# A change to a kernel

A Trainium2 kernel in raw Bass. Each change is traced through the code before it is run; then its result is given, and at the end why.

## The inputs

From the reference program:

~~~python
kernel_name = 'mk_metaformer_d2_conv_nchw128_r4_c515b0'
~~~

The reference program's inputs, by name, type and shape:

~~~text
x: float32 [4, 32, 28, 28]
L0_conv_w_shift1: float32 [32, 32, 1, 1]
L0_conv_w_add1: float32 [32, 32, 1, 1]
L0_conv_bn1_gamma: float32 [32]
L0_conv_bn1_beta: float32 [32]
L0_conv_bn1_mean: float32 [32]
L0_conv_bn1_var: float32 [32]
L0_conv_w_shift2: float32 [32, 32, 3, 3]
L0_conv_w_add2: float32 [32, 32, 3, 3]
L0_conv_bn2_gamma: float32 [32]
L0_conv_bn2_beta: float32 [32]
L0_conv_bn2_mean: float32 [32]
L0_conv_bn2_var: float32 [32]
L0_ffn_ffn_w1: float32 [33, 19, 32, 128]
L0_ffn_ffn_b1: float32 [33, 19, 128]
L0_ffn_ffn_w2: float32 [33, 19, 128, 32]
L0_ffn_ffn_b2: float32 [33, 19, 32]
L0_ffn_wq: float32 [33, 19, 32, 32]
L0_ffn_wk: float32 [33, 19, 32, 32]
L0_ffn_wv: float32 [33, 19, 32, 32]
L0_ffn_wo: float32 [33, 19, 32, 32]
L0_ffn_attn_mask: bool [33, 19]
L0_ffn_ffn_mask: bool [33, 19]
L1_conv_w1: float32 [32, 32, 3, 3]
L1_conv_b1: float32 [32]
L1_conv_w2: float32 [32, 32, 3, 3]
L1_conv_b2: float32 [32]
L1_conv_s_in: float32 [1]
L1_conv_s_a1: float32 [1]
L1_conv_s_a2: float32 [1]
L1_ffn_sigma: float32 [16]
L1_ffn_phi: float32 [1024, 16]
L1_ffn_M_u: float32 [4, 3, 32, 32]
L1_ffn_M_phi_plus: float32 [4, 16, 32, 32]
L1_ffn_M_phi_minus: float32 [4, 16, 32, 32]
L1_ffn_log_weights: float32 [4]
L1_ffn_gumbel: float32 [4]
~~~

## The kernel

This version passes the check below. Parts that the changes do not touch are left out, as marked.

~~~python
from contextlib import ExitStack, contextmanager
import concourse.bass as bass
from concourse import mybir
F32 = mybir.dt.float32
BF16 = mybir.dt.bfloat16
I32 = mybir.dt.int32
U32 = mybir.dt.uint32
U8 = mybir.dt.uint8
ALU = mybir.AluOpType
ACT = mybir.ActivationFunctionType
AX = mybir.AxisListType
ds = bass.ds
P = 128
NIMG, C, SIDE = 4, 32, 28
T = SIDE * SIDE
QU = T // 4
HT = T // 2
HROWS = SIDE // 2
PS_ = SIDE + 2
PADF = 904
NB, NOPS, HID = 33, 19, 128
# ... lines 22 to 24 left out
QT, NQ = 112, 7
NK = 16
NPH = T // 2
LE, LO = NPH + 127, NPH + 128
MAGIC = 12582912.0
SCALE = float(C) ** -0.5
SEGS = [(0, 49, 3), (49, 98, 2), (98, 196, 1), (196, 392, 0)]
PC = dict(g=0, be=2, mu=4, va=6, cb=8, sc=10, lw=13, gu=17, sg=21, n=25)
_c, CC = 0, {}
for _n, _w in (("bones", 128), ("vsel", 32), ("spread", 512), ("eps5", 1), ("eps6", 1), ("head", 0), ("ident", 128), ("nident", 128), ("sel1", 256), ("sel2", 256), ("corr", 128),
               ("perm", 128), ("zero", 128), ("ones", 128), ("dsel", 128), ("dmask", 1),
               ("iota", 4), ("blk4", NB), ("opw", NOPS)):
# ... lines 37 to 72 stand in the diff
    with e.Fori(0, STEPS[0]):
        with e.If(e.snap(code, min_val=0, max_val=4 * NB + 7) > 0):
            with e.Fori(0, STEPS[1]):
                with e.If(e.snap(code, min_val=0, max_val=4 * NB + 7) > 0):
# ... lines 77 to 83 left out
def build(nc, x, par, con, ws1, wa1c, wa1r, ws2, wa2c, wa2r, amt, fmt, fwa, fwb, aw,
          cw1, cw2, phe, pho, mpp, mpm, mu, out):
    with ExitStack() as ctx:
        def sb(name, shape, dt=F32):
            return ctx.enter_context(nc.sbuf_tensor(name, shape, dt))
# ... lines 89 to 111 stand in the diff
        W1R = sb("W1R", [P, HID + 1]); W1B = sb("W1B", [P, 4, HID]); W2S = sb("W2S", [P, C + 1])
# ... lines 113 to 129 stand in the diff
            a = CC[name]
            return CON[0:rows, a:a + (w or P)]
        def par_(name, i=0, w=1):
            return PAR[:, PC[name] + i:PC[name] + i + w]
        def half(ap, h):
            return ap[:, h * HT:(h + 1) * HT]
        def quarter(ap, q):
            return ap[:, q * QU:(q + 1) * QU]
        def rows(ap, h, dh=0, dw=0):
            v = ap[:, 0:PS_ * PS_].rearrange("p (a b) -> p a b", a=PS_)
            return v[:, h * HROWS + dh:h * HROWS + dh + HROWS, dw:dw + SIDE]
        def bank(b, w=HT, rows_=slice(0, P)):
# ... lines 142 to 158 stand in the diff
            "wmx_part wmx_rows wmx_row wmx_bc q_sc q_chain cq_chain cq_done x2_ready q_xin cc_done cv_relu cv_q x3_ready "
            "wexp w_soft w_chain sg_ready d_chain d_ready ar_done ut_done ut_ready urv_ready u_done uev_act uev_dve mix_done y_ready stored"
        ).split()}
        ctx.enter_context(nc.allow_non_contiguous_dma("weights' rows are short"))
        block = ctx.enter_context(nc.Block())
# ... lines 164 to 176 stand in the diff
            sp.dma_start(MPM[:, :, :], mpm).then_inc(s["mst_in"], 16)
            for b in range(NIMG):
                sp.dma_start(MUR[32 * b:32 * b + 32, :, :], mu).then_inc(s["mst_in"], 16)
# ... lines 180 to 185 stand in the diff
            raw = sp.alloc_register("sp_raw")
            sp.load(raw, KINT[0:1, 0:1], bass_reorder=False)
            sp.reg_mov(code, sp.snap(raw) & (OPW - 1))
            chosen = sp.alloc_register("sp_chosen")
            sp.reg_mov(chosen, 1)
            with active_steps(sp, code) as c:
# ... lines 192 to 205 left out
                sp.sem_inc(s["sp_woke"], 1)
# ... lines 207 to 210 left out
            sp.dma_start(out, Y1[:, :]).then_inc(s["stored"], 16)
            sp.wait_ge(s["stored"], 16)
        @block.gpsimd
        def _(g):
            hd = CC["head"]
# ... lines 216 to 227 stand in the diff
                chain += 1
                ins.then_inc(s["d_chain"], 1)
                g.wait_ge(s["d_chain"], chain)
            g.wait_ge(s["mst_in"], 16 * 6)
# ... lines 232 to 251 left out
            g.wait_ge(s["cw_in"], 32)
            cq = 0
            def qlink(ins):
                nonlocal cq
                cq += 1
                ins.then_inc(s["cq_chain"], 1)
                g.wait_ge(s["cq_chain"], cq)
            for i, (src, dst) in enumerate(((CW1, CQ1), (CW2, CQ2))):
                qlink(g.tensor_scalar(src[:, :], src[:, :], QS[:, 2 + i:3 + i], -128.0, ALU.mult, ALU.max))
                qlink(g.tensor_scalar(src[:, :], src[:, :], 127.0, MAGIC, ALU.min, ALU.add))
                g.tensor_scalar(dst[:, :], src[:, :], -MAGIC, None, ALU.add).then_inc(s["cq_done"], 1)
# ... lines 263 to 280 stand in the diff
                for h in range(2):
                    a.wait_ge(s["ln_cent"], 2 * k + h + 1)
                    a.activation(half(SQ, h), half(XC, h), ACT.Square).then_inc(s["ln_sq"], 1)
# ... lines 284 to 330 stand in the diff
            norm(1, "eps5")
            a.wait_ge(s["decided"], 1)
# ... lines 333 to 395 left out
            for i in range(2):
                for h in range(2):
                    a.wait_ge(s["cc_done"], 2 * i + h + 1)
                    a.activation(half(SQ, h), bank(4 + h), ACT.Relu, bias=QS[:, 10 + i:11 + i],
                                 scale=QS[:, 8 + i:9 + i]).then_inc(s["cv_relu"], 1)
            norm(3, "eps5")
            a.wait_ge(s["zeroed"], 6)
            for h in range(2):
                a.wait_ge(s["ln_out"], 6 + h + 1)
                lo = h * HT
                a.activation(URV[:, 1024 - lo - HT:1024 - lo], UPZ[:, 2 + lo + HT - 1:2 + lo - 1:-1],
                             ACT.Copy).then_inc(s["urv_ready"], 1)
            a.wait_ge(s["ut_done"], 1)
            a.activation(UT[:, 0:4, :], PS[:, 4, 0:512].rearrange("p (i m) -> p i m", i=4), ACT.Copy).then_inc(s["ut_ready"], 1)
            for u in range(0, 64, 2):
                a.wait_ge(s["u_done"], u + 1)
                if u >= 8:
                    a.wait_ge(s["mix_done"], u // 4 - 1)
                a.activation(UEV[:, u % 8, :], bank(u % 6), ACT.Copy).then_inc(s["uev_act"], 1)
# ... lines 415 to 420 stand in the diff
                    v.tensor_tensor(half(XC, h), half(src, h), bank(h), ALU.subtract).then_inc(s["ln_cent"], 1)
                v.wait_ge(s["ln_sd"], k + 1)
                v.reciprocal(RSC[:, :], SDC[:, :]).then_inc(s["ln_rs"], 1)
                for h in range(2):
                    v.wait_ge(s["ln_bc"], 2 * k + h + 1)
                    v.tensor_tensor(dst(h), half(XC, h), bank(h), ALU.mult).then_inc(s["ln_out"], 1)
            nw = 0
            def wl(ins):
                nonlocal nw
                nw += 1
# ... lines 431 to 437 stand in the diff
            wl(v.tensor_scalar(WSM[:, 4:8], WSM[:, 0:4], WSM[:, 13:14], None, ALU.subtract))
            v.memset(WSM[:, 16:24], -1.0).then_inc(s["bn_chain"], 1)
            v.wait_ge(s["x_in"], 16)
# ... lines 441 to 478 stand in the diff
                nonlocal nk
                nk += 1
                ins.then_inc(s["key_chain"], 1)
# ... lines 482 to 509 left out
            v.wait_ge(s["cw_in"], 32)
            v.tensor_reduce(WMX[:, 0:1], CW1[:, :], AX.X, ALU.max, apply_absolute_value=True).then_inc(s["wmx_part"], 1)
            v.tensor_reduce(WMX[:, 1:2], CW2[:, :], AX.X, ALU.max, apply_absolute_value=True).then_inc(s["wmx_part"], 1)
            v.wait_ge(s["wexp"], 1)
            v.wait_ge(s["con_in"], 16)
            wl(v.reciprocal(WSM[:, 14:15], WSM[:, 12:13]))
            wl(v.tensor_scalar(WSM[:, 16:20], WSM[:, 8:12], WSM[:, 14:15], None, ALU.mult))
            wl(v.max(MX8[:, :], WSM[:, 16:24]))
            wl(v.max_index(WIX[:, :], MX8[:, :], WSM[:, 16:24]))
            wl(v.tensor_copy(WSM[:, 15:16], WIX[:, 0:1]))
# ... lines 520 to 572 stand in the diff
            norm(1, X1, lambda h: half(H, h))
            def decide(count):
                v.wait_ge(s["row_done"], count)
                row = PS[0:1, 6, 0:NOPS]
# ... lines 577 to 595 left out
            with active_steps(v, code) as c:
# ... lines 597 to 645 left out
                with v.If((c & 2) > 0):
# ... lines 647 to 652 left out
                    for u in range(1, 8, 2):
                        v.wait_ge(s["ffn_h1"], k * 8 + (u + 1))
                        v.tensor_scalar(HIDT[:, u, :], bank(u % 4), B1S, 0.0, ALU.add, ALU.max).then_inc(s["hid_dve"], 1)
                    v.wait_ge(s["ffn_out"], k * 2 + 2)
                    v.tensor_scalar(half(H, 1), bank(5), B2S, None, ALU.add).then_inc(s["ffn_h"], 1)
# ... lines 658 to 663 left out
                v.reg_mov(code, v.snap(code) & (OPW - 1))
            norm(2, X, lambda h: half(XN, h))
# ... lines 666 to 672 stand in the diff
                v.tensor_scalar(rows(XQP, h, 1, 1), grid(half(SD, h)), -MAGIC, None, ALU.add).then_inc(s["q_xin"], 1)
            for h in range(2):
                v.wait_ge(s["cv_relu"], h + 1)
                hold(half(SQ, h), QS[:, 5:6], 0.0, 255.0, half(XC, h))
                v.tensor_scalar(rows(HQP, h, 1, 1), grid(half(XC, h)), -MAGIC, None, ALU.add).then_inc(s["cv_q"], 1)
            for h in range(2):
# ... lines 679 to 681 left out
                v.scalar_tensor_tensor(half(X1, h), half(RS, h), par_("sc", 2), half(X, h), ALU.mult, ALU.add).then_inc(s["x3_ready"], 1)
# ... lines 683 to 698 left out
        def _(t):
            def mm(out_, lhsT, rhs, start=True, stop=True):
                return t.matmul(out_, lhsT, rhs, start=start, stop=stop, skip_group_check=True)
# ... lines 702 to 704 left out
            def spread(h, to):
                for q in (2 * h, 2 * h + 1):
                    last = mm(PS[:, to + h, QU * (q % 2):QU * (q % 2) + QU], con_("spread", 512)[:, P * q:P * q + P], RSC[:, :])
                return last
            def norm(k, src, ready=None):
# ... lines 710 to 716 left out
                for q in range(4):
                    t.wait_ge(s["ln_sq"], 2 * k + q // 2 + 1)
                    last = mm(PS[32 * q:32 * q + 32, 2, 0:QU], con_("vsel", C), quarter(SQ, q))
                last.then_inc(s["ln_var"], 1)
# ... lines 721 to 723 left out
                    spread(h, 0).then_inc(s["ln_bc"], 1)
            t.wait_ge(s["idle_src"], 1)
# ... lines 726 to 781 stand in the diff
                mm(PS[0:1, 6, 0:32], H[:, 0:1], con_("ident", 32)).then_inc(s["row_done"], 1)
                keep_warm(WARM["choice"])
# ... lines 784 to 791 left out
            with active_steps(t, code) as c:
                keep_warm(WARM["weights"])
                with t.If((c & 1) > 0):
# ... lines 795 to 800 left out
                    for j in range(NQ):
                        last = mm(PS[0:QT, 6 + j // 4, P * (j % 4):P * (j % 4) + P], H[:, QT * j:QT * j + QT], W4B[:, 2, :])
                    last.then_inc(s["v_proj"], 1)
                    t.wait_ge(s["keys_done"], k + 1)
                    def scores(b, j):
# ... lines 806 to 812 left out
                        for h in range(2):
                            last = mm(PS[0:QT, pr + h, 0:HT], KEYS[:, QT * j:QT * j + QT], half(QZ[:, b, :], h))
                        last.then_inc(s["st_done"], 1)
                    def maxima_transposed(b):
                        t.wait_ge(s["top_step"], k * 24 + (6 * b + 6))
                        for j in range(NQ):
                            last = mm(PS[0:QT, 2 + j // 4, QT * (j % 4):QT * (j % 4) + QT], TOP[0:QT, QT * j:QT * j + QT],
                                      con_("ident", QT, QT))
                        last.then_inc(s["top_tr"], 1)
                    def maxima_spread(b):
# ... lines 823 to 828 left out
                        for lo in (0, 112, 224, 336, 392, 448, 560, 672):
                            j, h = lo // QT, lo // HT
                            n = min(QT * (j + 1), HT if lo < HT else T) - lo
                            last = mm(PS[0:QT, 4 + h, lo - HT * h:lo - HT * h + n], SMX[0:QT, j:j + 1].to_broadcast([QT, QT]),
                                      con_("nident", QT, QT)[:, lo - QT * j:lo - QT * j + n])
                        last.then_inc(s["mrow_done"], 1)
                    def weigh(b, pair):
# ... lines 836 to 841 left out
                        for h in range(2):
                            for w in range(2):
                                for e in range(2):
                                    j = 2 * pair + e
                                    if j < NQ:
                                        q = 64 * w + 32 * e
                                        last = mm(PS[q:q + 32, 6 + h, 0:HT],
# ... lines 849 to 874 left out
                    for b in range(NIMG):
                        for q in range(4):
                            last = mm(PS[32 * q:32 * q + 32, 4, 0:QU], con_("dsel")[:, 32 * b:32 * b + 32], quarter(AE[b], q),
                                      b == 0, b == 3)
                    last.then_inc(s["att_den"], 1)
                    for h in range(2):
                        for b in range(NIMG):
                            last = mm(PS[32 * b:32 * b + 32, h, 0:HT], W4B[:, 3, 0:C], half(AE[b], h))
# ... lines 883 to 980 left out
    con = np.zeros((P, CC["n"]), np.float32)
# ... lines 982 to 985 left out
    for c8 in range(8):
# ... lines 987 to 990 left out
        cg, b, c8 = r // 32, (r // 8) % 4, r % 8
# ... lines 992 to 1019 left out
    par = np.zeros((P, PC["n"]), np.float32)
# ... lines 1021 to 1029 left out
    ws2 = i["L0_conv_w_shift2"].reshape(C, C, 9).transpose(1, 2, 0)
# ... lines 1031 to 1046 left out
        "wa1c": np.tile(i["L0_conv_w_add1"].reshape(C, C).T, (NIMG, 1)),
        "wa1r": i["L0_conv_w_add1"].reshape(C, C)[co_of_r],
        "ws2": ws2r,
        "wa2c": np.tile(wa2.transpose(1, 2, 0).reshape(C, 9 * C), (NIMG, 1)),
# ... lines 1051 to 1071 left out
~~~

## The check

Each version is built for the chip and then run in the instruction-level simulator with its race detector on. The run must end, and the outputs must be finite and agree with the reference within bounds. A version can fail by a data race, a semaphore race, a deadlock, NaN or inf, wrong values, a read of memory that it has not written, or a refusal by the build. The simulator fills memory that was never written with NaN and refuses most reads of bytes that still belong to an earlier tile.

## Change 1, to the kernel above

~~~diff
--- before.py
+++ after.py
@@ -37,36 +37,14 @@
     CC[_n] = _c
     _c += _w
 CC["n"] = _c
-def on_scalar(c8, cg):
-    return (c8 + 2 * cg) % 8 in (0, 3, 6) or (c8, cg) == (5, 0)
-RG = 3
-DVE_BY = [0]
-ACT_BY = [0]
-for _c8 in range(8):
-    _a = sum(on_scalar(_c8, _g) for _g in range(4))
-    ACT_BY.append(ACT_BY[-1] + _a)
-    DVE_BY.append(DVE_BY[-1] + 4 - _a)
-KINDS = ((0, 1, 1, 0, 0, 0, 2), (0, 1, 1, 2, 1, 0, 0), (1, 0, 1, 0, 0, 2, 1), (2, 0, 0, 1, 1, 1, 0))
-def _row_plan():
-    units = []
-    for cg in range(4):
-        on_act = [c8 for c8 in range(8) if on_scalar(c8, cg)]
-        on_dve = [c8 for c8 in range(8) if not on_scalar(c8, cg)]
-        acts = [(c8, (dw,)) for dw in range(3) for c8 in on_act]
-        pairs = [(c8, (0, 1)) for c8 in on_dve[:3]]
-        ones = [(c8, (2,)) for c8 in on_dve[:3]] + [(c8, (dw,)) for dw in range(3) for c8 in on_dve[3:]]
-        units.append([(acts, ones, pairs)[KINDS[cg][p % 7]].pop(0) for p in range(21)])
-    return [[units[cg][p] for cg in range(4)] for p in range(21)]
-PLAN = _row_plan()
-GROUPS = len(PLAN)
-assert GROUPS % RG == 0
-DVE_ROW = [0]
-ACT_ROW = [0]
-for _units in PLAN:
-    _a = sum(on_scalar(_u[0], _g) for _g, _u in enumerate(_units))
-    ACT_ROW.append(ACT_ROW[-1] + _a)
-    DVE_ROW.append(DVE_ROW[-1] + 4 - _a)
-PAIRS = sum(len(_u[1]) == 2 for _units in PLAN for _u in _units)
+def on_scalar(c8, cg=0):
+    return c8 in (1, 4, 6)
+RG = 5
+CQ = 8
+NG = CQ + 9 * CQ
+ON_ACT = [on_scalar(g % CQ) for g in range(NG)]
+ACT_UPTO = [sum(ON_ACT[:g]) for g in range(NG + 1)]
+DVE_UPTO = [g - a for g, a in enumerate(ACT_UPTO)]
 @contextmanager
 def active_steps(e, code):
     assert STEPS[0] * STEPS[1] * STEPS[2] >= NB
@@ -89,23 +67,30 @@
         def sem(name):
             return ctx.enter_context(nc.semaphore(name))
         PS = ctx.enter_context(nc.psum_tensor("PS", [P, 8, 512], F32))
-        X = sb("X", [P, T]); XN = sb("XN", [P, T]); XC = sb("XC", [P, T]); SQ = sb("SQ", [P, T])
-        SD = sb("SD", [P, T]); RS = sb("RS", [P, T]); SDC = sb("SDC", [P, QU]); RSC = sb("RSC", [P, QU]); Y1 = sb("Y1", [P, T])
-        H1P = sb("H1P", [P, PADF]); Y2P = sb("Y2P", [P, PADF])
+        X = sb("X", [P, T]); XN = sb("XN", [P, T])
+        TMP = sb("TMP", [P, NIMG * PS_ * PS_])
+        XC, SQ, SD, RS = (TMP[:, n * T:n * T + T] for n in range(4))
+        SDC = sb("SDC", [P, QU]); RSC = sb("RSC", [P, QU]); Y1 = sb("Y1", [P, T])
+        H1P = sb("H1P", [P, PADF]); S2P = sb("S2P", [P, PADF])
+        Y2R = TMP[:, :].rearrange("p (b t) -> p b t", b=NIMG)
         X1 = sb("X1", [P, T]); HSUM = sb("H", [P, PS_ * SIDE]); H = HSUM[:, 0:T]
-        arena = sb("arena", [P, 2 * NQ * T])
-        RING = arena[:, 0:4 * RG * T].rearrange("p (n t) -> p n t", n=4 * RG)
+        pool_ = sb("pool_", [P, 2 * NQ * T + NK * (NPH + 1)])
+        RING = pool_[:, 0:RG * NIMG * T].rearrange("p (n b t) -> p n b t", n=RG, b=NIMG)
+        arena = pool_[:, 0:2 * NQ * T]
+        HO = pool_[:, 2 * NQ * T:].rearrange("p (k t) -> p k t", k=NK)
         SCR = arena[:, :].rearrange("p (n t) -> p n t", n=2 * NQ)
         HIDT = arena[:, 0:4 * T].rearrange("p (n t) -> p n t", n=8)
         UEV = arena[:, 0:4 * T].rearrange("p (n t) -> p n t", n=8)
-        HE = sb("HE", [P, NK, NPH]); HO = sb("HO", [P, NK, NPH + 1])
+        HE = sb("HE", [P, NK, NPH])
         QZ = sb("QZ", [P, 4, T])
+        Y1R = QZ
         PAR = sb("PAR", [P, PC["n"]]); CON = sb("CON", [P, CC["n"]])
-        WS1 = sb("WS1", [P, P]); WA1 = sb("WA1", [P, C]); WA1R = sb("WA1R", [P, C])
-        WS2 = sb("WS2", [P, 9, P]); WA2 = sb("WA2", [P, 9 * C]); WA2R = sb("WA2R", [P, 9 * C])
+        WS1 = sb("WS1", [P, P]); DMK = sb("DMK", [P, 1]); CORRN = sb("CORRN", [P, C])
+        WA1 = sb("WA1", [P, CQ]); WA1R = sb("WA1R", [P, C])
+        WS2 = sb("WS2", [P, 9, P]); WA2 = sb("WA2", [P, 9 * CQ]); WA2R = sb("WA2R", [P, 9 * C])
         BN = sb("BN", [P, 24])
         AMT = sb("AMT", [P, NOPS * NB], U8); FMT = sb("FMT", [P, NOPS * NB], U8)
-        AMF = XC[:, 0:NOPS * NB]; KEYT = sb("KEYT", [P, NOPS * NB])
+        AMF = HSUM[:, 0:NOPS * NB]; KEYT = sb("KEYT", [P, NOPS * NB])
         LOOK = sb("LOOK", [P, NOPS * NB]); NEXT = sb("NEXT", [P, NOPS]); CAND = sb("CAND", [P, NOPS]); MX8 = sb("MX8", [P, 8])
         KMAX = sb("KMAX", [P, 1]); PREV = sb("PREV", [P, 1])
         KINT = sb("KINT", [P, 1], I32); PINT = sb("PINT", [P, 1], I32)
@@ -113,17 +98,19 @@
         B1S = W2S[:, C:C + 1]; B2S = W1R[:, HID:HID + 1]
         W4R = sb("W4R", [P, 4, C]); W4B = sb("W4B", [P, 4, P])
         VT = sb("VT", [P, NQ, P]); SMX = sb("SMX", [P, NQ])
+        XS9 = Y1
+        UT = WS2[:, 0:8, :]
         KEYS = Y1; TOP = SD
         AE = [X, XN, XC, SQ]
         CW1 = sb("CW1", [P, 9 * P]); CW2 = sb("CW2", [P, 9 * P])
         CQ1 = sb("CQ1", [P, 9 * P], BF16); CQ2 = sb("CQ2", [P, 9 * P], BF16)
         XQP = H1P[:, 0:PADF // 2].bitcast(BF16); HQP = H1P[:, PADF // 2:PADF].bitcast(BF16)
+        WS1N = CQ2[:, 0:2 * C].bitcast(F32)
+        WS2N = CQ1[:, 0:9 * 2 * C].bitcast(F32).rearrange("p (k m) -> p k m", k=9)
         WMX = sb("WMX", [P, 2]); WRW = sb("WRW", [P, 2]); QS = sb("QS", [P, 24])
         MPP = sb("MPP", [P, 4, P]); MPM = sb("MPM", [P, 4, P]); MSC = sb("MSC", [P, 4, P])
         ASEG = sb("ASEG", [P, 2, 4, P]); MUR = sb("MUR", [P, 4, 96]); MUS = sb("MUS", [P, 4, 96])
         MUB = sb("MUB", [P, 12, P]); WSM = sb("WSM", [P, 48]); WIX = sb("WIX", [P, 8], U32)
-        UT = WS2[:, 0:8, :]
-        XS9 = RS
         UPZ = CW1[:, 0:2 + 1024]
         URV = CW2[:, 0:1024]
         def con_(name, w=None, rows=P):
@@ -142,17 +129,23 @@
             return PS[rows_, b, 0:w]
         def score_banks(b, j):
             return 0 if b and j == 0 else 2 * ((j + 1) % 2)
-        def window(dh, dw):
-            return Y2P[:, ds(dh * PS_ + dw, SIDE * PS_)].rearrange("p (a b) -> p a b", b=PS_)[:, :, 0:SIDE]
+        def window(tap):
+            v = Y2R.rearrange("p b (r c) -> p b r c", r=PS_)
+            return v[:, :, tap // 3:tap // 3 + SIDE, tap % 3:tap % 3 + SIDE]
+        def inner(b0, h, n=2):
+            v = Y2R.rearrange("p b (r c) -> p b r c", r=PS_)
+            return v[:, b0:b0 + n, 1 + h * HROWS:1 + h * HROWS + HROWS, 1:1 + SIDE]
         def grid(ap):
             return ap.rearrange("p (a b) -> p a b", b=SIDE)
-        SEL = {True: con_("sel1", 256).rearrange("p (c m) -> p c m", c=8),
-               False: con_("sel2", 256).rearrange("p (c m) -> p c m", c=8)}
+        SEL = {True: con_("sel1", 256).rearrange("p (c m) -> p c m", c=CQ),
+               False: con_("sel2", 256).rearrange("p (c m) -> p c m", c=CQ)}
+        def by_image(src, n, c0=0, w=None):
+            return [(slice(32 * b, 32 * b + 32), bass.AP(src.tensor, c0 + 8 * n * b, [[32 * n, 4], [n, 8], [1, w or n]])) for b in range(NIMG)]
         s = {n: sem(n) for n in (
-            "sp_woke idle_src x_low_in x_in par_in con_in wa1_in w_a_in sum_in mask_in ws2_in cw_in strip_in mst_in "
+            "sp_woke idle_src corr_in ws_rep x_low_in x_in par_in con_in wa1_in w_a_in sum_in mask_in ws2_in cw_in strip_in mst_in "
             "ln_mean ln_cent ln_sq ln_var ln_sd ln_rs ln_bc ln_out con_head "
-            "bn_sd bn_ready bn_chain pads zeroed c1_done y1_ready ring_free dve_unit pair_part act_unit adder_done "
-            "h1_ready c2_done y2_ready xs9_ready xs9_chain h2_ready perm_done x1_tmp x1_ready "
+            "bn_sd bn_ready bn_chain pads zeroed c1_done y1_ready ring_free dve_unit act_unit adder_done "
+            "h1_ready c2_done y2_ready s2_done s2_ready xs9_ready xs9_chain h2_ready x1_tmp x1_ready "
             "key_chain key_ready row_done decided "
             "ffn_wa ffn_wb att_w ffn_diag ffn_h1 hid_act hid_dve ffn_out ffn_h att_diag wo_diag att_proj keys_done qz_act qz_dve v_proj v_done "
             "st_done score_cp top_step top_tr smax_done mrow_done less_max exp_done pv_done ae_done att_den att_rs att_bc att_wo att_num att_h "
@@ -164,13 +157,23 @@
         @block.sync
         def _(sp):
             sp.dma_start(half(X, 0), half(x, 0)).then_inc(s["x_in"], 16)
-            sp.dma_start(PAR[:, :], par).then_inc(s["par_in"], 16)
-            sp.dma_start(WS1[:, :], ws1).then_inc(s["wa1_in"], 16)
-            sp.dma_start(WA1[:, :], wa1c).then_inc(s["wa1_in"], 16)
-            sp.dma_start(WA1R[:, :], wa1r).then_inc(s["sum_in"], 16)
-            sp.dma_start(WA2R[:, :], wa2r).then_inc(s["sum_in"], 16)
-            sp.dma_start(WS2[:, :, :], ws2).then_inc(s["ws2_in"], 16)
-            sp.dma_start(WA2[:, :], wa2c).then_inc(s["w_a_in"], 16)
+            for q, rows_ in by_image(par, PC["n"], 0, PC["cb"]):
+                sp.dma_start(PAR[q, 0:PC["cb"]], rows_).then_inc(s["par_in"], 16)
+            sp.dma_start(PAR[:, PC["cb"]:], par[:, PC["cb"]:]).then_inc(s["par_in"], 16)
+            sp.dma_start(WS1N, bass.AP(ws1.tensor, 0, [[C * P + C, NIMG], [P, C], [1, C]])).then_inc(s["wa1_in"], 16)
+            sp.dma_start(WA1[:, :], bass.AP(wa1c.tensor, 0, [[CQ, 4], [C, C], [1, CQ]])).then_inc(s["wa1_in"], 16)
+            for q, rows_ in by_image(con, CC["n"], CC["dmask"], 1):
+                sp.dma_start(DMK[q, :], rows_).then_inc(s["sum_in"], 16)
+            for q, rows_ in by_image(wa1r, C):
+                sp.dma_start(WA1R[q, :], rows_).then_inc(s["sum_in"], 16)
+            for q, rows_ in by_image(wa2r, 9 * C):
+                sp.dma_start(WA2R[q, :], rows_).then_inc(s["sum_in"], 16)
+            for b in range(NIMG):
+                for g in range(4):
+                    sp.dma_start(WS2N[32 * b + 8 * g:32 * b + 8 * g + 8, :, :],
+                                 bass.AP(ws2.tensor, (32 * g + 8 * b) * 9 * P + C * b, [[9 * P, 8], [P, 9], [1, C]])).then_inc(s["ws2_in"], 16)
+            for q in range(4):
+                sp.dma_start(WA2[32 * q:32 * q + 32, :], bass.AP(wa2c.tensor, CQ * q, [[9 * C, C], [C, 9], [1, CQ]])).then_inc(s["w_a_in"], 16)
             sp.dma_start(AMT[0:1, :], amt).then_inc(s["mask_in"], 16)
             sp.dma_start(FMT[0:1, :], fmt).then_inc(s["mask_in"], 16)
             sp.dma_start(MPP[:, :, :], mpp).then_inc(s["mst_in"], 16)
@@ -180,6 +183,7 @@
             sp.dma_start(CW1[:, :], cw1).then_inc(s["cw_in"], 16)
             sp.dma_start(CW2[:, :], cw2).then_inc(s["cw_in"], 16)
             sp.dma_start(HE[:, :, :], bass.AP(phe.tensor, 0, [[1, P], [LE, NK], [1, NPH]])).then_inc(s["strip_in"], 16)
+            sp.wait_ge(s["adder_done"], 2)
             sp.dma_start(HO[:, :, :], bass.AP(pho.tensor, 0, [[1, P], [LO, NK], [1, NPH + 1]])).then_inc(s["strip_in"], 16)
             sp.wait_ge(s["decided"], 1)
             code = sp.alloc_register("sp_code"); which = sp.alloc_register("sp_which")
@@ -216,12 +220,29 @@
             g.dma_start(CON[:, 0:hd], con[:, 0:hd]).then_inc(s["con_head"], 16)
             g.dma_start(CON[:, hd:], con[:, hd:]).then_inc(s["con_in"], 16)
             g.memset(H1P[:, :], 0.0).then_inc(s["pads"], 1)
-            g.memset(Y2P[:, :], 0.0).then_inc(s["pads"], 1)
+            g.memset(S2P[:, :], 0.0).then_inc(s["pads"], 1)
+            g.wait_ge(s["wa1_in"], 32)
+            g.tensor_copy(WS1[:, :].rearrange("p (n m) -> p n m", n=4),
+                          WS1N.unsqueeze(1).to_broadcast([P, 4, C])).then_inc(s["ws_rep"], 1)
+            g.wait_ge(s["con_in"], 16)
+            g.tensor_copy(CORRN[0:C, :].rearrange("p (a c) -> p a c", a=4),
+                          con_("corr").rearrange("p (a b c) -> p a b c", a=4, b=NIMG)[0:C, :, 0, :]).then_inc(s["corr_in"], 1)
+            g.wait_ge(s["ws2_in"], 256)
+            for tap in range(9):
+                g.tensor_copy(WS2[:, tap, :].rearrange("p (n m) -> p n m", n=4),
+                              WS2N[:, tap, :].unsqueeze(1).to_broadcast([P, 4, C])).then_inc(s["ws_rep"], 1)
             g.memset(W1B[:, :, :], 0.0).then_inc(s["zeroed"], 1)
             g.memset(W4B[:, :, :], 0.0).then_inc(s["zeroed"], 1)
             g.memset(MUB[:, :, :], 0.0).then_inc(s["zeroed"], 1)
+            g.wait_ge(s["ln_out"], 2)
+            edge = Y2R.rearrange("p b (r c) -> p b r c", r=PS_)
+            for e in (edge[:, :, 0, :], edge[:, :, PS_ - 1, :], edge[:, :, 1:1 + SIDE, 0], edge[:, :, 1:1 + SIDE, PS_ - 1]):
+                g.memset(e, 0.0).then_inc(s["pads"], 1)
+            g.wait_ge(s["adder_done"], 1)
             g.memset(QZ[:, :, :], 0.0).then_inc(s["zeroed"], 1)
             g.wait_ge(s["zeroed"], 4)
+            g.wait_ge(s["adder_done"], 2)
+            g.memset(H1P[:, :], 0.0).then_inc(s["pads"], 1)
             chain = 0
             def link(ins):
                 nonlocal chain
@@ -263,18 +284,6 @@
             g.wait_ge(s["cq_done"], 2)
             g.memset(UPZ, 0.0).then_inc(s["zeroed"], 1)
             g.memset(URV, 0.0).then_inc(s["zeroed"], 1)
-            g.wait_ge(s["y2_ready"], 2)
-            g.memset(H1P[:, :], 0.0).then_inc(s["pads"], 1)
-            y2 = Y2P[:, 0:PS_ * PS_].rearrange("p (a b) -> p a b", a=PS_)
-            hs = HSUM[:, :].rearrange("p (a b) -> p a b", a=PS_)
-            g.tensor_tensor(hs, y2[:, :, 0:SIDE], y2[:, :, 1:1 + SIDE], ALU.add).then_inc(s["xs9_chain"], 1)
-            g.wait_ge(s["xs9_chain"], 1)
-            g.tensor_tensor(hs, hs, y2[:, :, 2:2 + SIDE], ALU.add).then_inc(s["xs9_chain"], 1)
-            g.wait_ge(s["xs9_chain"], 2)
-            xs = grid(XS9[:, :])
-            g.tensor_tensor(xs, hs[:, 0:SIDE, :], hs[:, 1:1 + SIDE, :], ALU.add).then_inc(s["xs9_chain"], 1)
-            g.wait_ge(s["xs9_chain"], 3)
-            g.tensor_tensor(xs, xs, hs[:, 2:2 + SIDE, :], ALU.add).then_inc(s["xs9_ready"], 1)
         @block.scalar
         def _(a):
             def norm(k, eps):
@@ -284,47 +293,50 @@
                 a.wait_ge(s["ln_var"], k + 1)
                 a.activation(SDC[:, :], bank(2, QU), ACT.Sqrt, bias=con_(eps, 1)).then_inc(s["ln_sd"], 1)
             a.dma_start(half(X, 1), half(x, 1)).then_inc(s["x_low_in"], 16)
-            a.wait_ge(s["par_in"], 16)
+            a.wait_ge(s["par_in"], 80)
             a.wait_ge(s["con_head"], 16)
             a.activation(BN[:, 0:2], par_("va", 0, 2), ACT.Sqrt, bias=con_("eps5", 1)).then_inc(s["bn_sd"], 1)
             a.activation(WSM[:, 36:40], par_("sg", 0, 4), ACT.Sqrt).then_inc(s["sg_ready"], 1)
             a.wait_ge(s["sg_ready"], 1)
             a.activation(WSM[:, 40:44], WSM[:, 36:40], ACT.Sqrt).then_inc(s["sg_ready"], 1)
             norm(0, "eps6")
-            a.wait_ge(s["c1_done"], 1)
-            a.activation(half(Y1, 0), bank(4), ACT.Copy).then_inc(s["y1_ready"], 1)
-            a.wait_ge(s["y1_ready"], 2)
+            for h in range(2):
+                a.wait_ge(s["c1_done"], h + 1)
+                a.activation(Y1R[:, 0:2, h * HT:h * HT + HT], PS[:, 4 - 4 * h:6 - 4 * h, 0:HT], ACT.Copy).then_inc(s["y1_ready"], 1)
+            a.wait_ge(s["y1_ready"], 4)
             a.wait_ge(s["wa1_in"], 32)
-            for g in range(8):
-                slot = g % RG
-                if g >= RG:
-                    a.wait_ge(s["ring_free"], g - RG + 1)
-                for cg in range(4):
-                    if on_scalar(g, cg):
-                        co = 8 * cg + g
-                        a.activation(RING[:, 4 * slot + cg, :], Y1[:, :], ACT.Abs, bias=WA1[:, co:co + 1],
-                                     scale=-1.0).then_inc(s["act_unit"], 1)
+            for g in range(CQ):
+                if ON_ACT[g]:
+                    if g >= RG:
+                        a.wait_ge(s["ring_free"], g - RG + 1)
+                    a.activation(RING[:, g % RG, :, :], Y1R[:, :, :], ACT.Abs, bias=WA1[:, g:g + 1],
+                                 scale=-1.0).then_inc(s["act_unit"], 1)
             a.wait_ge(s["adder_done"], 1)
             a.wait_ge(s["bn_ready"], 1)
-            a.wait_ge(s["pads"], 2)
+            a.wait_ge(s["pads"], 1)
             for h in range(2):
                 a.activation(rows(H1P, h, 1, 1), grid(bank(6 + h)), ACT.Relu, bias=BN[:, 10:11],
                              scale=BN[:, 8:9]).then_inc(s["h1_ready"], 1)
             a.wait_ge(s["w_chain"], 2)
             a.activation(WSM[:, 8:12], WSM[:, 4:8], ACT.Exp, accum_out=WSM[:, 12:13]).then_inc(s["wexp"], 1)
             a.activation(WSM[:, 44:45], con_("eps6", 1), ACT.Sqrt)
-            a.wait_ge(s["c2_done"], 1)
-            a.activation(rows(Y2P, 0, 1, 1), grid(bank(4)), ACT.Copy).then_inc(s["y2_ready"], 1)
-            a.wait_ge(s["y2_ready"], 2)
-            a.wait_ge(s["w_a_in"], 16)
-            with a.Fori(0, 3) as dh:
-                for p, units in enumerate(PLAN):
-                    a.wait_ge(s["ring_free"], dh * GROUPS + (8 + p - RG + 1))
-                    for cg, (c8, dws) in enumerate(units):
-                        if on_scalar(c8, cg):
-                            a.activation(grid(RING[:, 4 * ((8 + p) % RG) + cg, :]), window(dh, dws[0]), ACT.Abs,
-                                         bias=WA2[:, ds(dh * 96 + (32 * dws[0] + 8 * cg + c8), 1)],
-                                         scale=-1.0).then_inc(s["act_unit"], 1)
+            a.wait_ge(s["pads"], 6)
+            for h in range(2):
+                a.wait_ge(s["c2_done"], h + 1)
+                a.activation(inner(0, h), PS[:, 4 * h:4 * h + 2, 0:HT].rearrange("p b (r c) -> p b r c", r=HROWS),
+                             ACT.Copy).then_inc(s["y2_ready"], 1)
+            a.wait_ge(s["y2_ready"], 4)
+            a.wait_ge(s["w_a_in"], 64)
+            for n in range(9 * CQ):
+                g = CQ + n
+                if n == CQ:
+                    for h in range(2):
+                        a.wait_ge(s["s2_done"], h + 1)
+                        a.activation(rows(S2P, h, 1, 1), grid(bank(4 + h)), ACT.Copy).then_inc(s["s2_ready"], 1)
+                if ON_ACT[g]:
+                    a.wait_ge(s["ring_free"], g - RG + 1)
+                    a.activation(RING[:, g % RG, :, :].rearrange("p b (r c) -> p b r c", r=SIDE), window(n // CQ), ACT.Abs,
+                                 bias=WA2[:, n:n + 1], scale=-1.0).then_inc(s["act_unit"], 1)
             a.wait_ge(s["adder_done"], 2)
             for h in range(2):
                 a.activation(half(SQ, h), bank(6 + h), ACT.Relu, bias=BN[:, 11:12], scale=BN[:, 9:10]).then_inc(s["h2_ready"], 1)
@@ -415,6 +427,24 @@
         @block.vector
         def _(v):
             nln = 0
+            nb = 2
+            def bl(ins):
+                nonlocal nb
+                nb += 1
+                ins.then_inc(s["bn_chain"], 1)
+                v.wait_ge(s["bn_chain"], nb)
+            def batch_norms():
+                v.wait_ge(s["sum_in"], 16 * 12)
+                v.tensor_reduce(BN[:, 2:3], WA1R[:, :], AX.X, ALU.add)
+                bl(v.tensor_reduce(BN[:, 3:4], WA2R[:, :], AX.X, ALU.add))
+                v.wait_ge(s["bn_sd"], 1)
+                bl(v.reciprocal(BN[:, 4:6], BN[:, 0:2]))
+                bl(v.tensor_tensor(BN[:, 6:8], BN[:, 4:6], par_("g", 0, 2), ALU.mult))
+                v.tensor_scalar(BN[:, 8:10], BN[:, 6:8], -1.0, None, ALU.mult)
+                v.wait_ge(s["con_in"], 16)
+                bl(v.scalar_tensor_tensor(BN[:, 12:14], BN[:, 2:4], DMK[:, 0:1], par_("mu", 0, 2), ALU.mult, ALU.subtract))
+                bl(v.tensor_tensor(BN[:, 14:16], BN[:, 12:14], BN[:, 6:8], ALU.mult))
+                v.tensor_tensor(BN[:, 10:12], BN[:, 14:16], par_("be", 0, 2), ALU.add).then_inc(s["bn_ready"], 1)
             def norm(k, src, dst, dst_free=None):
                 for h in range(2):
                     v.wait_ge(s["ln_mean"], 2 * k + h + 1)
@@ -431,7 +461,7 @@
                 ins.then_inc(s["w_chain"], 1)
                 v.wait_ge(s["w_chain"], nw)
             v.memset(XC[:, 0:QU], 0.0).then_inc(s["idle_src"], 1)
-            v.wait_ge(s["par_in"], 16)
+            v.wait_ge(s["par_in"], 80)
             wl(v.tensor_tensor(WSM[:, 0:4], par_("lw", 0, 4), par_("gu", 0, 4), ALU.add))
             v.tensor_reduce(WSM[:, 13:14], WSM[:, 0:4], AX.X, ALU.max).then_inc(s["bn_chain"], 1)
             v.wait_ge(s["bn_chain"], 1)
@@ -441,38 +471,19 @@
             v.wait_ge(s["x_low_in"], 16)
             norm(0, X, lambda h: half(XN, h))
             v.wait_ge(s["bn_chain"], 2)
-            nb = 2
-            def bl(ins):
-                nonlocal nb
-                nb += 1
-                ins.then_inc(s["bn_chain"], 1)
-                v.wait_ge(s["bn_chain"], nb)
-            def batch_norms():
-                v.wait_ge(s["sum_in"], 32)
-                v.tensor_reduce(BN[:, 2:3], WA1R[:, :], AX.X, ALU.add)
-                bl(v.tensor_reduce(BN[:, 3:4], WA2R[:, :], AX.X, ALU.add))
-                v.wait_ge(s["bn_sd"], 1)
-                bl(v.reciprocal(BN[:, 4:6], BN[:, 0:2]))
-                bl(v.tensor_tensor(BN[:, 6:8], BN[:, 4:6], par_("g", 0, 2), ALU.mult))
-                v.tensor_scalar(BN[:, 8:10], BN[:, 6:8], -1.0, None, ALU.mult)
-                bl(v.scalar_tensor_tensor(BN[:, 12:14], BN[:, 2:4], con_("dmask", 1), par_("mu", 0, 2), ALU.mult, ALU.subtract))
-                bl(v.tensor_tensor(BN[:, 14:16], BN[:, 12:14], BN[:, 6:8], ALU.mult))
-                v.tensor_tensor(BN[:, 10:12], BN[:, 14:16], par_("be", 0, 2), ALU.add).then_inc(s["bn_ready"], 1)
-            v.wait_ge(s["c1_done"], 2)
-            v.tensor_copy(half(Y1, 1), bank(5)).then_inc(s["y1_ready"], 1)
-            v.wait_ge(s["y1_ready"], 2)
+            for h in range(2):
+                v.wait_ge(s["c1_done"], h + 1)
+                v.tensor_copy(Y1R[:, 2:4, h * HT:h * HT + HT], PS[:, 6 - 4 * h:8 - 4 * h, 0:HT]).then_inc(s["y1_ready"], 1)
+            v.wait_ge(s["y1_ready"], 4)
             v.wait_ge(s["wa1_in"], 32)
-            for g in range(8):
-                slot = g % RG
-                if g == 4:
+            for g in range(CQ):
+                if g == 5:
                     batch_norms()
-                if g >= RG:
-                    v.wait_ge(s["ring_free"], g - RG + 1)
-                for cg in range(4):
-                    if not on_scalar(g, cg):
-                        co = 8 * cg + g
-                        v.tensor_scalar(RING[:, 4 * slot + cg, :], Y1[:, :], WA1[:, co:co + 1], None,
-                                        ALU.max).then_inc(s["dve_unit"], 1)
+                if not ON_ACT[g]:
+                    if g >= RG:
+                        v.wait_ge(s["ring_free"], g - RG + 1)
+                    v.tensor_scalar(RING[:, g % RG, :, :], Y1R[:, :, :], WA1[:, g:g + 1], None,
+                                    ALU.max).then_inc(s["dve_unit"], 1)
             v.wait_ge(s["mask_in"], 32)
             nk = 0
             def kl(ins):
@@ -520,53 +531,70 @@
             wl(v.tensor_scalar(WSM[:, 28:32], con_("iota", 4), WSM[:, 15:16], None, ALU.is_equal))
             wl(v.tensor_tensor(WSM[:, 32:36], WSM[:, 28:32], WSM[:, 16:20], ALU.subtract))
             v.tensor_tensor(WSM[:, 24:28], WSM[:, 32:36], WSM[:, 16:20], ALU.add).then_inc(s["w_soft"], 1)
-            v.wait_ge(s["wmx_rows"], 1)
-            v.tensor_reduce(WRW[0:1, :], PS[0:1, 0, 0:256].rearrange("p (a b) -> p a b", a=2), AX.X, ALU.max).then_inc(s["wmx_row"], 1)
-            v.wait_ge(s["wmx_bc"], 1)
+            v.wait_ge(s["pads"], 6)
+            for h in range(2):
+                v.wait_ge(s["c2_done"], h + 1)
+                v.tensor_copy(inner(2, h), PS[:, 4 * h + 2:4 * h + 4, 0:HT].rearrange("p b (r c) -> p b r c", r=HROWS)).then_inc(s["y2_ready"], 1)
             nq = 0
             def ql(ins):
                 nonlocal nq
                 nq += 1
                 ins.then_inc(s["q_chain"], 1)
                 v.wait_ge(s["q_chain"], nq)
-            ql(v.tensor_scalar(QS[:, 0:2], PS[:, 1, 0:2], 1.0 / 127.0, None, ALU.mult))
-            v.reciprocal(QS[:, 2:4], QS[:, 0:2]).then_inc(s["q_sc"], 1)
-            ql(v.reciprocal(QS[:, 4:7], par_("sc", 0, 3)))
-            ql(v.tensor_tensor(QS[:, 8:10], QS[:, 0:2], par_("sc", 0, 2), ALU.mult))
-            ql(v.reciprocal(QS[:, 12:14], QS[:, 8:10]))
-            ql(v.tensor_tensor(QS[:, 14:16], par_("cb", 0, 2), QS[:, 12:14], ALU.mult))
-            ql(v.tensor_scalar(QS[:, 14:16], QS[:, 14:16], -2.0 ** 31, 2.0 ** 31, ALU.max, ALU.min))
-            ql(v.tensor_scalar(QS[:, 16:18], QS[:, 14:16], MAGIC, -MAGIC, ALU.add, ALU.add))
-            ql(v.tensor_tensor(QS[:, 18:20], QS[:, 14:16], QS[:, 14:16], ALU.mult))
-            ql(v.tensor_scalar(QS[:, 18:20], QS[:, 18:20], 2.0 ** 44, None, ALU.is_lt))
-            ql(v.tensor_tensor(QS[:, 16:18], QS[:, 16:18], QS[:, 14:16], ALU.subtract))
-            ql(v.tensor_tensor(QS[:, 16:18], QS[:, 16:18], QS[:, 18:20], ALU.mult))
-            ql(v.tensor_tensor(QS[:, 16:18], QS[:, 16:18], QS[:, 14:16], ALU.add))
-            ql(v.tensor_tensor(QS[:, 10:12], QS[:, 16:18], QS[:, 8:10], ALU.mult))
-            v.wait_ge(s["c2_done"], 2)
-            v.tensor_copy(rows(Y2P, 1, 1, 1), grid(bank(5))).then_inc(s["y2_ready"], 1)
-            v.wait_ge(s["y2_ready"], 2)
-            v.wait_ge(s["w_a_in"], 16)
-            with v.Fori(0, 3) as dh:
-                done = 0
-                for p, units in enumerate(PLAN):
-                    v.wait_ge(s["ring_free"], dh * GROUPS + (8 + p - RG + 1))
-                    mine = [(cg, u) for cg, u in enumerate(units) if not on_scalar(u[0], cg)]
-                    for cg, (c8, dws) in sorted(mine, key=lambda m: -len(m[1][1])):
-                        ins = v.tensor_scalar(grid(RING[:, 4 * ((8 + p) % RG) + cg, :]), window(dh, dws[0]),
-                                              WA2[:, ds(dh * 96 + (32 * dws[0] + 8 * cg + c8), 1)], None, ALU.max)
-                        ins.then_inc(s["dve_unit" if len(dws) == 1 else "pair_part"], 1)
-                    for cg, (c8, dws) in mine:
-                        if len(dws) == 2:
-                            done += 1
-                            v.wait_ge(s["pair_part"], dh * PAIRS + done)
-                            unit = grid(RING[:, 4 * ((8 + p) % RG) + cg, :])
-                            v.scalar_tensor_tensor(unit, window(dh, dws[1]),
-                                                   WA2[:, ds(dh * 96 + (32 * dws[1] + 8 * cg + c8), 1)], unit,
-                                                   ALU.max, ALU.add).then_inc(s["dve_unit"], 1)
-            for h in range(2):
-                v.wait_ge(s["perm_done"], h + 1)
-                v.tensor_tensor(half(XC, h), bank(4 + h), half(XN, h), ALU.add).then_inc(s["x1_tmp"], 1)
+            def widest():
+                v.wait_ge(s["wmx_rows"], 1)
+                v.tensor_reduce(WRW[0:1, :], PS[0:1, 0, 0:256].rearrange("p (a b) -> p a b", a=2), AX.X, ALU.max).then_inc(s["wmx_row"], 1)
+            def scales():
+                v.wait_ge(s["wmx_bc"], 1)
+                ql(v.tensor_scalar(QS[:, 0:2], PS[:, 1, 0:2], 1.0 / 127.0, None, ALU.mult))
+                v.reciprocal(QS[:, 2:4], QS[:, 0:2]).then_inc(s["q_sc"], 1)
+                ql(v.reciprocal(QS[:, 4:7], par_("sc", 0, 3)))
+                ql(v.tensor_tensor(QS[:, 8:10], QS[:, 0:2], par_("sc", 0, 2), ALU.mult))
+                ql(v.reciprocal(QS[:, 12:14], QS[:, 8:10]))
+                ql(v.tensor_tensor(QS[:, 14:16], par_("cb", 0, 2), QS[:, 12:14], ALU.mult))
+            y2 = S2P[:, 0:PS_ * PS_].rearrange("p (a b) -> p a b", a=PS_)
+            hs = HSUM[:, :].rearrange("p (a b) -> p a b", a=PS_)
+            xs = grid(XS9[:, :])
+            def box(step):
+                if step == 0:
+                    v.wait_ge(s["s2_ready"], 2)
+                    v.tensor_tensor(hs, y2[:, :, 0:SIDE], y2[:, :, 1:1 + SIDE], ALU.add).then_inc(s["xs9_chain"], 1)
+                else:
+                    v.wait_ge(s["xs9_chain"], step)
+                if step == 1:
+                    v.tensor_tensor(hs, hs, y2[:, :, 2:2 + SIDE], ALU.add).then_inc(s["xs9_chain"], 1)
+                if step == 2:
+                    v.tensor_tensor(xs, hs[:, 0:SIDE, :], hs[:, 1:1 + SIDE, :], ALU.add).then_inc(s["xs9_chain"], 1)
+                if step == 3:
+                    v.tensor_tensor(xs, xs, hs[:, 2:2 + SIDE, :], ALU.add).then_inc(s["xs9_ready"], 1)
+            def biases():
+                ql(v.tensor_scalar(QS[:, 14:16], QS[:, 14:16], -2.0 ** 31, 2.0 ** 31, ALU.max, ALU.min))
+                ql(v.tensor_scalar(QS[:, 16:18], QS[:, 14:16], MAGIC, -MAGIC, ALU.add, ALU.add))
+                ql(v.tensor_tensor(QS[:, 18:20], QS[:, 14:16], QS[:, 14:16], ALU.mult))
+                ql(v.tensor_scalar(QS[:, 18:20], QS[:, 18:20], 2.0 ** 44, None, ALU.is_lt))
+                ql(v.tensor_tensor(QS[:, 16:18], QS[:, 16:18], QS[:, 14:16], ALU.subtract))
+                ql(v.tensor_tensor(QS[:, 16:18], QS[:, 16:18], QS[:, 18:20], ALU.mult))
+                ql(v.tensor_tensor(QS[:, 16:18], QS[:, 16:18], QS[:, 14:16], ALU.add))
+                ql(v.tensor_tensor(QS[:, 10:12], QS[:, 16:18], QS[:, 8:10], ALU.mult))
+            v.wait_ge(s["y2_ready"], 4)
+            v.wait_ge(s["w_a_in"], 64)
+            for n in range(9 * CQ):
+                g = CQ + n
+                if n == 20:
+                    widest()
+                if n == 32:
+                    scales()
+                if n == 44:
+                    biases()
+                if n in (14, 26, 38, 50):
+                    box((n - 14) // 12)
+                if not ON_ACT[g]:
+                    v.wait_ge(s["ring_free"], g - RG + 1)
+                    v.tensor_scalar(RING[:, g % RG, :, :].rearrange("p b (r c) -> p b r c", r=SIDE), window(n // CQ),
+                                    WA2[:, n:n + 1], None, ALU.max).then_inc(s["dve_unit"], 1)
+            for h in range(2):
+                v.wait_ge(s["h2_ready"], h + 1)
+                v.tensor_tensor(half(XC, h), half(SQ, h), half(XN, h), ALU.add).then_inc(s["x1_tmp"], 1)
                 v.wait_ge(s["x1_tmp"], h + 1)
                 v.scalar_tensor_tensor(half(X1, h), half(XC, h), 0.0, half(X, h), ALU.max, ALU.add).then_inc(s["x1_ready"], 1)
             v.wait_ge(s["x1_ready"], 2)
@@ -666,7 +694,7 @@
             def hold(src, recip, low, high, tmp):
                 ql(v.tensor_scalar(tmp, src, recip, low, ALU.mult, ALU.max))
                 ql(v.tensor_scalar(tmp, tmp, high, MAGIC, ALU.min, ALU.add))
-            v.wait_ge(s["pads"], 3)
+            v.wait_ge(s["pads"], 7)
             for h in range(2):
                 v.wait_ge(s["ln_out"], 4 + h + 1)
                 hold(half(XN, h), QS[:, 4:5], -128.0, 127.0, half(SD, h))
@@ -726,56 +754,59 @@
             keep_warm(WARM["inputs"], XC)
             t.wait_ge(s["con_head"], 16)
             norm(0, X)
-            t.wait_ge(s["wa1_in"], 32)
+            t.wait_ge(s["ws_rep"], 1)
             for h in range(2):
                 t.wait_ge(s["ln_out"], h + 1)
-                mm(bank(4 + h), WS1[:, :], half(XN, h)).then_inc(s["c1_done"], 1)
-            def group(c8s, slot):
+                for b in range(NIMG):
+                    q = slice(32 * b, 32 * b + 32)
+                    last = mm(bank(4 - 4 * h + b), WS1[q, :], half(XN, h)[q, :])
+                last.then_inc(s["c1_done"], 1)
+            def group(g):
+                t.wait_ge(s["dve_unit"], DVE_UPTO[g + 1])
+                t.wait_ge(s["act_unit"], ACT_UPTO[g + 1])
                 for h in range(2):
-                    for cg in range(4):
-                        last = mm(PS[32 * cg:32 * cg + 32, 6 + h, 0:HT], SEL[on_scalar(c8s[cg], cg)][:, c8s[cg], :],
-                                  half(RING[:, 4 * slot + cg, :], h), start=False, stop=False)
-                return last
+                    for b in range(NIMG):
+                        last = mm(PS[32 * b:32 * b + 32, 6 + h, 0:HT], SEL[ON_ACT[g]][:, g % CQ, :], half(RING[:, g % RG, b, :], h), False, False)
+                last.then_inc(s["ring_free"], 1)
             t.wait_ge(s["con_in"], 16)
-            t.wait_ge(s["y1_ready"], 2)
-            for h in range(2):
-                mm(bank(6 + h), con_("corr"), half(Y1, h))
-            for g in range(8):
-                t.wait_ge(s["dve_unit"], DVE_BY[g + 1])
-                t.wait_ge(s["act_unit"], ACT_BY[g + 1])
-                last = group([g] * 4, g % RG)
-                last.then_inc(s["ring_free"], 1)
+            t.wait_ge(s["y1_ready"], 4)
+            t.wait_ge(s["corr_in"], 1)
+            for h in range(2):
+                for b in range(NIMG):
+                    mm(PS[32 * b:32 * b + 32, 6 + h, 0:HT], CORRN[0:C, :], half(Y1R[0:C, b, :], h), True, False)
+            for g in range(CQ):
+                group(g)
             mm(PS[0:1, 5, 500:501], CON[:, 0:1], CON[:, 0:1]).then_inc(s["adder_done"], 1)
-            t.wait_ge(s["ws2_in"], 16)
+            t.wait_ge(s["ws_rep"], 10)
             for h in range(2):
                 for tap in range(9):
                     if h == 0 and tap in (0, 6):
                         t.wait_ge(s["h1_ready"], tap // 6 + 1)
-                    if h and tap == 2:
-                        t.wait_ge(s["wmx_part"], 2)
-                        for i in range(2):
-                            last = mm(PS[0:1, 0, 128 * i:128 * i + 128], WMX[:, i:i + 1], con_("ident"))
-                        last.then_inc(s["wmx_rows"], 1)
-                    if h and tap == 5:
-                        t.wait_ge(s["wmx_row"], 1)
-                        mm(PS[:, 1, 0:2], con_("ones", P, 1), WRW[0:1, :]).then_inc(s["wmx_bc"], 1)
-                    last = mm(grid(bank(4 + h)), WS2[:, tap, :], rows(H1P, h, tap // 3, tap % 3), tap == 0, tap == 8)
+                    for b in range(NIMG):
+                        q = slice(32 * b, 32 * b + 32)
+                        last = mm(grid(bank(4 * h + b)), WS2[q, tap, :], rows(H1P, h, tap // 3, tap % 3)[q], tap == 0, tap == 8)
                 last.then_inc(s["c2_done"], 1)
-            t.wait_ge(s["y2_ready"], 2)
-            for h in range(2):
-                mm(grid(bank(6 + h)), con_("zero"), rows(Y2P, h, 1, 1))
-            with t.Fori(0, 3) as dh:
-                for p, units in enumerate(PLAN):
-                    t.wait_ge(s["dve_unit"], dh * DVE_ROW[GROUPS] + (DVE_BY[8] + DVE_ROW[p + 1]))
-                    t.wait_ge(s["act_unit"], dh * ACT_ROW[GROUPS] + (ACT_BY[8] + ACT_ROW[p + 1]))
-                    group([c8 for c8, _ in units], (8 + p) % RG).then_inc(s["ring_free"], 1)
+            t.wait_ge(s["y2_ready"], 4)
+            for h in range(2):
+                for b in range(NIMG):
+                    last = mm(grid(PS[32 * b:32 * b + 32, 4 + h, 0:HT]), CORRN[0:C, :], inner(b, h, 1)[0:C, 0, :, :])
+                last.then_inc(s["s2_done"], 1)
+            for h in range(2):
+                mm(bank(6 + h), con_("zero"), half(Y1R[:, 0, :], h), True, False)
+            for n in range(9 * CQ):
+                if n == 8:
+                    t.wait_ge(s["wmx_part"], 2)
+                    for i in range(2):
+                        last = mm(PS[0:1, 0, 128 * i:128 * i + 128], WMX[:, i:i + 1], con_("ident"))
+                    last.then_inc(s["wmx_rows"], 1)
+                if n == 26:
+                    t.wait_ge(s["wmx_row"], 1)
+                    mm(PS[:, 1, 0:2], con_("ones", P, 1), WRW[0:1, :]).then_inc(s["wmx_bc"], 1)
+                group(CQ + n)
             t.wait_ge(s["xs9_ready"], 1)
             for h in range(2):
-                last = mm(bank(6 + h), con_("corr"), half(XS9, h), start=False, stop=False)
+                last = mm(bank(6 + h), con_("ident"), half(XS9, h), False, False)
             last.then_inc(s["adder_done"], 1)
-            for h in range(2):
-                t.wait_ge(s["h2_ready"], h + 1)
-                mm(bank(4 + h), con_("perm"), half(SQ, h)).then_inc(s["perm_done"], 1)
             norm(1, X1, "x1_ready")
             t.wait_ge(s["ln_out"], 4)
             def token_row():
~~~

### Trace

1. The diff, in order.
- Plan: `on_scalar`, `RG = 5`, `CQ = 8`, `NG = 80`, prefix counts `ACT_UPTO` and `DVE_UPTO`.
- SBUF: `TMP` holds XC, SQ, SD, RS and `Y2R`. `pool_` holds RING, arena and HO. `Y1R = QZ`, AMF in HSUM, XS9 = Y1, WS1N in CQ2, WS2N in CQ1, new DMK and CORRN.
- Views `window`, `inner`, `by_image`, and the semaphore list.
- Sync: permuted loads, and HO waits for `adder_done` 2.
- GpSimd: replications, CORRN, edge memsets, later QZ and H1P memsets. The old box sum goes.
- Scalar and Vector: four-image units, new evacuations, `box`, `widest`, `scales`, `biases`.
- Tensor: K=32 matmuls per image, `group(g)`, S2, a zero-matmul on `Y1R`, an identity correction. The perm matmul goes.

2. Space. TMP is 4·900·4 = 14400 bytes against 12544, so +1856. `pool_` is (10976+6288)·4 = 69056, equal to the old arena plus HO. DMK and CORRN add 132. WA1 loses 96 and WA2 864. Growth is 1028 bytes. Adding every printed tensor: up to `pool_` 108160, HE and QZ 145792, PAR and CON (2139 columns) 154448, convolution weights, BN and masks 162650, keys and small tiles 167866, W1R to SMX 176734, CW and CQ 190558, mixer tiles and the rest 210350. The usable space is about 212992, and rounding about 55 tensors does not plainly use up the remaining 2642 bytes.

3. Load counts. `par_in` gets 4+1 DMAs, 80. `sum_in` gets 4+4+4, 16·12 = 192. `ws2_in` gets 16, 256. `w_a_in` gets 4, 64. `wa1_in` gets 2, 32. Every wait equals its full total. `by_image` sends source row 32cg+8b+c8 to partition 32b+8cg+c8, the inverse of `cg, b, c8 = r // 32, (r // 8) % 4, r % 8`.

4. Are the replicated layouts right? WS1N takes diagonal blocks with step C·P+C. `WS1[q, :]` has K=32 and M=128, so `Y1R[32n+ci, b]` is image b copied four times. WA1[32n+ci, g] is the weight for co = 8n+g. SEL maps 32n+ci to column 8n+g, which is co, and output partitions are 32b+co. CORRN[ci, 8a+c] comes from `corr` with b=0. WS2N's offset (32g+8b)·9P + 32b picks the block of image b. The stage 2 correction is linear, so box-summing S2 and adding it by `ident` is equivalent.

5. PSUM. c1 with h=0 writes banks 4..7, and with h=1 banks 0..3 after `ln_out` 2, when Vector has read banks 0 and 1. Row tiles of different b go to different banks, as the Trainium skill's "PSUM — Partial Sum Buffer" page requires of row tiles that write at the same time. S2 goes to banks 4 and 5 after `y2_ready` 4. The maxima use banks 0 and 1, free by then. No bank conflict appears.

6. Ring. At g=5, slot 0, the producers wait for `ring_free` 1. At g=40, slot 0, they wait for 36. At g=79, slot 4, they wait for 75. `group(g)` waits for the prefix counts through g+1 and adds one. RING ends at column 15680 and overlaps HO from 10976, but Sync waits for `adder_done` 2, which follows the last group.

7. Cross waits. Vector at n=20 needs `wmx_rows`, raised by Tensor at n=8. Tensor at n=26 needs `wmx_row` from Vector's n=20. Vector at n=32 needs `wmx_bc` from Tensor's n=26, whose groups lie below 26. `box` at n=14 needs `s2_ready` 2, from Scalar at n=8. Its chain waits 1, 2, 3 match its increments. No cycle.

8. TMP. Edges are zeroed after `ln_out` 2, when XC has been read. `inner` writers wait for `pads` 6, counting H1P, S2P and four edges. H2 writes SQ only after `adder_done` 2, when the windows are finished. AMF and `hs` share HSUM, both used by Vector in the printed lines; the key lines are left out.

9. QZ under its new name. GpSimd has:
`g.wait_ge(s["adder_done"], 1)`
`g.memset(QZ[:, :, :], 0.0).then_inc(s["zeroed"], 1)`
Stage 1 reads of Y1R by Scalar, Vector and the correction matmuls are covered, because `adder_done` 1 follows all eight groups and the correction matmuls.

10. Does anything still read Y1R after `adder_done` 1? Tensor, after stage 2's convolution, issues
`mm(bank(6 + h), con_("zero"), half(Y1R[:, 0, :], h), True, False)`
for h = 0 and 1. It reads QZ[:, 0, 0:392] and QZ[:, 0, 392:784], bytes the memset writes. What stands between? Tensor waits `ws_rep` 10, `h1_ready` 1 and 2, `y2_ready` 4. `ws_rep` is raised before the memset. `h1_ready` needs `adder_done` 1, `bn_ready`, `pads` 1. `y2_ready` needs `c2_done` and `pads` 6, and the sixth pad is the last edge memset, issued before the QZ memset. The memset's own signal is `zeroed`, and no printed Tensor wait before the matmul asks for it.

11. Could GpSimd raise something later that reaches Tensor? After the memset it waits `zeroed` 4, then `adder_done` 2, which Tensor raises only after all of stage 2. So no later GpSimd increment can come before the zero-matmul. The reverse order is absent too: the memset waits only for `adder_done` 1, which Tensor raises before the convolution. Vector's key lines are left out, but none is shown carrying `zeroed`. The Trainium skill's "Trainium Architecture — The Big Picture" page calls unsynchronised engines touching the same memory a real hazard. The product with zero is harmless, since both contents are finite, yet write and read are unordered.

12. Remaining places. H1P's second memset follows `adder_done` 2, and the reader waits for `pads` 7. WS1N and WS2N are copied out by GpSimd before the same engine writes CQ1 and CQ2, with semaphore waits between. XS9 in Y1 is read before `adder_done` 2, ahead of the KEYS use. Those close.

13. Weighing: layouts, counts, banks and space close. The memset of QZ against the zero-matmul's read of Y1R has no order on any schedule the printed lines allow. Values would stay right, so the forecast is a report of a data race on QZ.

Verdict before the run: it fails with a data race (chance of passing: 9 in 100).

### Result

The version failed with a data race.

~~~text
RaceCondition: Single-core race (core 0)
READ(QZ) without proper synchronization with prior op WRITE(QZ) which is Pool instruction #27, but this READ is only synchronized with Pool instructions through #26.
Prior Instruction I-250 :  PL Memset wait:S[adder_done]>=1 out=[dt.float32@QZ_set:[[3136, 128], [1, 3136]]] mode=Const constant=0  update:S[zeroed]++1
Current Instruction I-1955 :  PE Matmult out=[dt.float32@PS_set+3072:[[4096, 128], [1, 392]]] in=[dt.float32@QZ_set:[[3136, 128], [1, 392]], dt.float32@CON_set+1698:[[2139, 128], [1, 128]]] start_tensor_calc=True stop_tensor_calc=False tile_size=(128, 128) tile_position=(0, 0) 
~~~

## Trying a fix

Step 10 found this: Pool's #27, the `QZ` memset behind `adder_done` 1, against PE's I-1955, the `con_("zero")` matmul, synchronised only through Pool #26. Any finite, ordered operand serves; `XN` is already waited for through `ln_out` 2, so no new wait is needed.

~~~diff
--- before.py
+++ after.py
@@ -793,5 +793,5 @@
                 last.then_inc(s["s2_done"], 1)
             for h in range(2):
-                mm(bank(6 + h), con_("zero"), half(Y1R[:, 0, :], h), True, False)
+                mm(bank(6 + h), con_("zero"), half(XN, h), True, False)
             for n in range(9 * CQ):
                 if n == 8:
~~~

`XN` is written by the first norm, and Tensor has already waited for both halves before reading them in the first convolution. No printed line rewrites it before `adder_done` 2, so the last read of `Y1R` beside the memset disappears and counts and space are unchanged. The remaining risk is a second fault in left-out lines, such as the key lines that now use `AMF` inside `HSUM`, hidden by this first report. Chance of passing: 82 in 100.

The patched version passed the check.

The run confirms that with `half(XN, h)` as operand the version passes the check; the patched version was not run on a chip. The patch cures the fault: no read of `Y1R` is left beside the memset, no wait is added, and nothing of the change's layout or overlap is given up. A Tensor wait for `zeroed` 4 before the matmul would also order the pair. The run contradicts the fear about the key lines.

## Why change 1 failed

The rule is the message's: a read must be ordered with an earlier write of the same bytes, even where the product does not depend on them. Before the change this matmul read Y2P behind `y2_ready` 2, and Y1 was separate from QZ.

On a chip the order is missing too, but the weights are `con_("zero")` and QZ holds finite old data or 0.0, so the product is zero either way. By that arithmetic only the checker objects; not run.

The trace in hindsight. The forecast was right. Steps 9 to 11 decided it: the memset is held only by `adder_done` 1, Tensor's coverage ends at the sixth pad, and GpSimd's next wait after `zeroed` 4 is `adder_done` 2, too late to order the read. The recount agrees: growth 1856 + 132 - 96 - 864 = 1028 bytes, ring waits 1, 36 and 75, `pads` 6 and 7. The patched version, which differs in one line, settles that space, the ring, the cross waits and the permuted loads pass the check. Step 8 left the key lines open because they are not printed, as did step 11; the same run passes with them in place. Step 8 is wrong to say that printed lines show Vector using `AMF`: they only define it. Step 12 calls the engine that waits for `pads` 7 a reader; in the printed lines it is Vector, which then writes `XQP` and `HQP`.

To carry over. When a buffer takes a second name (`Y1R = QZ`), order every read under one name with every write under the other, including a read whose product is multiplied by zero. Either the read waits for the write, or the write waits for the read, whichever order the values need.
